# A change to a kernel

A Trainium2 kernel in raw Bass. Each change is traced through the code before it is run; then its result is given, and at the end why.

## The inputs

From the reference program:

~~~python
kernel_name = 'mk_early_fusion_embed_d1_tok_img768_r4_34a771'
~~~

The reference program's inputs, by name, type and shape:

~~~text
x: float32 [8, 3, 518, 518]
x_txt: int32 [8, 32]
L0_tok_conv_w: float32 [192, 3, 16, 16]
L0_tok_conv_b: float32 [192]
L0_tok_pos_table: float32 [1024, 192]
L0_txt_weight: float32 [192, 50257]
L0_attn_W_attn: float32 [192, 576]
L0_attn_b_attn: float32 [576]
L0_attn_P_q: float32 [192, 96]
L0_attn_P_k: float32 [192, 96]
L0_attn_P_v: float32 [192, 96]
L0_attn_W_back: float32 [96, 192]
L0_attn_W_proj: float32 [192, 192]
L0_attn_b_proj: float32 [192]
L0_ffn_w1: float32 [768, 192]
L0_ffn_g1: float32 [192]
L0_ffn_w2: float32 [192, 768]
L0_ffn_g2: float32 [768]
~~~

## The kernel

This version passes the check below. Parts that the changes do not touch are left out, as marked.

~~~python
from contextlib import ExitStack
import concourse.bass as bass
import numpy as np
from concourse import mybir
F32 = mybir.dt.float32
BF16 = mybir.dt.bfloat16
F16 = mybir.dt.float16
I32 = mybir.dt.int32
ALU = mybir.AluOpType
ACT = mybir.ActivationFunctionType
AX_X = mybir.AxisListType.X
P = 128
B, C_IN, IMG, PATCH = 8, 3, 518, 16
SIDE = IMG // PATCH
NPATCH = SIDE * SIDE
NTXT = 32
S = NPATCH + NTXT
D, DC, H = 192, 96, 12
HD = DC // H
DH = D // 2
DFF = 768
KC = C_IN * PATCH * PATCH
KT = KC // P
NT = NPATCH // P
NTT = NT + 1
GRP = 4
W = GRP * P
HALVES = NT // GRP
NGRP = B * HALVES
TXT_TILES = B * NTXT // P
NPART = 6
KROWS = NPART * HD
MROW = 96
KALL = MROW + 4
EXP_SHIFT = 10.375
VW = HD + 1
VP = 3
TOK = B * S
CT = TOK // P
FT = DFF // P
UPW = DFF // 2
NEG = -1.0e30
MAGIC = 1.5 * 2.0 ** 23
LN_EPS, RMS_EPS, Q_EPS = 1e-5, 1e-6, 1e-5
PARTS_Q = (0, 1, 2, 0, 1, 0)
PARTS_K = (0, 0, 0, 1, 1, 2)
def s2_chunks(j):
    left = S - P * j
    n = -(-left // 512)
    w = -(-left // (n * 32)) * 32
    return [(c * w, min(w, left - c * w)) for c in range(n)]
ORDER = range(NT, -1, -1)
CHUNKS = [(j, a, w) for j in ORDER for a, w in s2_chunks(j)]
NS2 = len(CHUNKS)
DONE_AT = [max(n for n, c in enumerate(CHUNKS) if c[0] == j) + 1 for j in range(NTT)]
POFF = [sum(S - P * i for i in range(j)) for j in range(NTT)]
PCOLS = POFF[NT] + NTXT
# ... lines 58 to 60 left out
BEHIND_AFTER = {0: (1,), 2: (0,)}
AV_AFTER = {5: (8, 7, 6), 7: (5,), 9: (4,), 11: (3,), 14: (2,)}
AV_OUT_AT = 3
MAXIMA_IN_AT = 13
RUNS = [(0, 512), (512, 512), (NPATCH, NTXT)]
POOL_CHUNKS = [n for n in range(NS2) if n % 2 == 0 and 0 < n < NS2 - 1]
DVE_CHUNKS = [n for n in range(NS2) if n not in POOL_CHUNKS]
def low_counts(n):
    back = 0 if n >= 0 else 1
    last = n + back * NS2
    return [sum(c <= last for c in chunks) - back * len(chunks) for chunks in (DVE_CHUNKS, POOL_CHUNKS)]
HEADS = B * H
CR = H * VW
RING2, RING3, RING5 = 2, 3, 5
SHARED = RING2 * KT * W + RING5 * 512 + PCOLS + RING2 * VP * S
CONSTANTS = 7
NSETUP = 16
SUM_STEPS = 13 + NT + 2
WEIGHT_STEPS = SUM_STEPS + 16
CGRP = 3
CG = CT // CGRP
TWO_PLACES = (0, 1, 0)
SINCE = (1, 3, 2)
NORM, QUANT = 7, 5
def early_fusion_kernel(nc, xT, idx, conv_w, conv_b, pos, emb, w_attn, p_q, p_k, p_v, w_back, w_proj, b_proj,
                        sum_rows, row_of_ones, w1, g1, w2, g2, out):
    q_dram = nc.dram_tensor("q_stacked", (B * DC, NPART, S), BF16, kind="Internal").ap()
    k_dram = nc.dram_tensor("k_stacked", (B * DC, NPART, S), BF16, kind="Internal").ap()
    v_dram = nc.dram_tensor("v_tiles", (B, H, P, NTT, VW, VP), BF16, kind="Internal").ap()
    c_dram = nc.dram_tensor("context", (HEADS, VW * VP, S), F32, kind="Internal").ap()
    h_dram = nc.dram_tensor("embedded", (B, S, D), F32, kind="Internal").ap()
    h2_dram = nc.dram_tensor("attended", (TOK, D), F32, kind="Internal").ap()
    with ExitStack() as ctx:
        def sb(name, shape, dt=F32):
            return ctx.enter_context(nc.sbuf_tensor(name, shape, dt))
        def sem(name):
            return ctx.enter_context(nc.semaphore(name))
        psum = ctx.enter_context(nc.psum_tensor("psum", [P, 8, 512], F32))
# ... lines 99 to 126 left out
        def region(shape, dt=F32):
            size = int(np.prod(shape)) * (1 if dt == F32 else 2) // (1 if dt == F32 else 4)
            at = taken[0]
            taken[0] += size
            assert taken[0] <= SHARED
            flat = shared[:, at:at + size]
            if dt != F32:
                flat = flat.bitcast(dt)
            if len(shape) == 1:
                return flat
            names = "abcd"[:len(shape)]
            return flat.rearrange(f"p ({' '.join(names)}) -> p {' '.join(names)}",
                                  **{name: size for name, size in zip(names[:-1], shape)})
# ... lines 140 to 160 left out
        av = sb("av", [96, RING3, 512])
        cx = region([RING2, VP, S])[0:CR]
        cxs = sb("cxs", [CR, S])
        sumrow = sb("sumrow", [CR, CR])
        rden = sb("rden", [CR, S])
        cxn = sb("cxn", [CR + 1, S])
        hB = sb("hB", [P, RING2, NTT, D])
        h2B = sb("h2B", [P, RING3, D])
        taken[0] = 0
        hC = region([RING3, CGRP, D])
        gl = region([CGRP, DFF])
# ... lines 172 to 188 left out
        setup_loaded = sem("setup_loaded")
# ... lines 190 to 210 left out
        lo_by_dve, lo_by_pool, av_step = sem("lo_by_dve"), sem("lo_by_pool"), sem("av_step")
        av_stored = [sem(f"av_stored{i}") for i in range(RING3)]
        batch_loaded = [sem("batch_loaded0"), sem("batch_loaded1")]
        cxs_step = sem("cxs_step")
        sums_done, rden_ready, cxn_ready = sem("sums_done"), sem("rden_ready"), sem("cxn_ready")
        proj_done, h2_ready = sem("proj_done"), sem("h2_ready")
        h2_stored = [sem(f"h2_stored{i}") for i in range(RING3)]
        hC_loaded = [sem(f"hC_loaded{i}") for i in range(RING3)]
        statsC_done, aggrC_done, centred, peak1_done = (sem("statsC_done"), sem("aggrC_done"), sem("centred"),
                                                        sem("peak1_done"))
# ... lines 221 to 229 left out
        def own_wait(eng):
            eng.sem_inc(waits_met, 1)
        def stage_c(eng, step):
            step(0, 0, 0)
            with eng.Fori(0, CG // RING3 - 1) as i:
                for m in range(RING3):
                    step(i * RING3 + m + 1, (m + 1) % RING3, i + (m + 1) // RING3)
            for g in range(CG - RING3, CG):
                step(g, g % RING3, g // RING3)
        def ahead(by, g, r, lap):
            return g + by, (r + by) % RING3, lap + (r + by) // RING3
        def left(g):
            return min(CG - 1 - g, 2) if isinstance(g, int) else 2
        def stage_b(head_step, eng):
            for k in range(RING3):
                head_step(k, k, 0, k == 0, False)
            with eng.Fori(1, HEADS // RING3 - 1) as i:
                for k in range(RING3):
                    head_step(i * RING3 + k, k, i, False, False)
            for k in range(RING3):
                head_step(HEADS - RING3 + k, k, HEADS // RING3 - 1, False, k == RING3 - 1)
        def v_part(part, tiles):
            return vA[:, :, 0:tiles, 0:HD, part].rearrange("p h t c -> p t h c")
        def v_psum(tiles):
            return vP[:, 0:tiles, :].rearrange("p t (h c) -> p t h c", h=H)
        def low_part(eng, n, j, a, w):
            rows = P if j < NT else NTXT
            cols = slice(POFF[j] + a, POFF[j] + a + w)
            return eng.tensor_tensor(wlo[0:rows, cols], w32[0:rows, n % RING5, 0:w], whi[0:rows, cols], ALU.subtract)
# ... lines 259 to 262 left out
        s1P = [psum[:, 2 * i:2 * i + 2, :].rearrange("p a b -> p (a b)") for i in range(RING2)]
        s2P = [psum[:, 4 + i, :] for i in range(RING3)]
        avP = psum[0:96, 7, :]
        sumsP = [psum[0:CR, 4 + i, 0:S // 3] for i in range(RING3)]
        projP = [psum[:, i, 0:D] for i in range(RING3)]
        x1TP = psum[0:DH, 0, 0:CGRP * P].bitcast(BF16).rearrange("p (a t) -> p a t", a=2)
        upP = [psum[:, 1 + 2 * i:3 + 2 * i, 0:UPW] for i in range(RING2)]
# ... lines 270 to 275 left out
        def _(sp):
            sp.dma_start(idx_sb[:], idx).then_inc(idx_loaded, 16)
            sp.dma_start(wat[:], w_attn).then_inc(setup_loaded, 16)
            sp.dma_start(pqkv[:, 0:2, :], p_q).then_inc(setup_loaded, 16)
            sp.dma_start(pqkv[:, 2:4, :], p_k).then_inc(setup_loaded, 16)
            sp.dma_start(pqkv[:, 4:6, :], p_v).then_inc(setup_loaded, 16)
            sp.dma_start(convw[:], conv_w).then_inc(setup_loaded, 16)
            sp.dma_start(xt[:, 0], xT[0]).then_inc(x_loaded[0], 16)
            sp.dma_start(posb[:], pos).then_inc(setup_loaded, 16)
            sp.dma_start(convb[:], conv_b.partition_broadcast(P)).then_inc(setup_loaded, 16)
            sp.dma_start(g1b[:], g1.partition_broadcast(P)).then_inc(setup_loaded, 16)
            sp.dma_start(g2b[:], g2.partition_broadcast(P)).then_inc(setup_loaded, 16)
            sp.dma_start(wbt[:], w_back).then_inc(setup_loaded, 16)
            sp.dma_start(wpj[:], w_proj).then_inc(setup_loaded, 16)
            sp.dma_start(wout[CR:CR + 1, :], b_proj).then_inc(setup_loaded, 16)
            sp.dma_start(sumrow[:], sum_rows).then_inc(setup_loaded, 16)
            sp.dma_start(cxn[CR:CR + 1, :], row_of_ones).then_inc(setup_loaded, 16)
            sp.dma_start(w1f[:], w1).then_inc(setup_loaded, 16)
            sp.dma_start(w2f[:], w2).then_inc(setup_loaded, 16)
            sp.dma_start(xt[:, 1], xT[1]).then_inc(x_loaded[1], 16)
            def store_group(g, b, half, tiles):
                lo, hi = half * W, half * W + W
                if b is None:
                    sp.wait_ge(h_ready, RING2 + NGRP * GRP + tiles)
                    for t in range(tiles):
                        for bb in range(GRP):
                            sp.dma_start(h_dram[GRP * t + bb, NPATCH:S, :],
                                         hA[NTXT * bb:NTXT * bb + NTXT, 0, t, :]).then_inc(h_stored[0], 16)
                else:
                    sp.wait_ge(h_ready, g * GRP + RING2 + tiles)
# ... lines 306 to 328 left out
            def batch_stores(b, prefetch):
                for half in range(HALVES):
                    g = b * HALVES + half
                    if prefetch:
                        sp.wait_ge(conv_done, g * GRP + GRP)
                        sp.dma_start(xt[:, half], xT[bass.ds(g + RING2, 1)].rearrange("a p k t -> (a p) k t")
                                     ).then_inc(x_loaded[half], 16)
                    store_group(g, b, half, GRP)
# ... lines 337 to 344 left out
            def load_head(seq, k):
                for ring, dram in ((qs, q_dram), (ks, k_dram)):
                    sp.dma_start(ring[0:KROWS, k, :], dram[bass.ds(seq * HD, HD)].rearrange("r s t -> (r s) t")
                                 ).then_inc(qkv_loaded[k], 16)
                v_head = v_dram.rearrange("b h p t c v -> (b h) p t (c v)")[bass.ds(seq, 1)]
                sp.dma_start(vs[:, k, 0:NT, :], v_head[:, :, 0:NT].rearrange("a p t c -> (a p) t c")
                             ).then_inc(qkv_loaded[k], 16)
                sp.dma_start(vs[0:NTXT, k, NT, :], v_head[:, 0:NTXT, NT].rearrange("a p c -> (a p) c")
                             ).then_inc(qkv_loaded[k], 16)
            for k in range(RING3):
                load_head(k, k)
            def head_io(seq, k, lap, first, last):
                sp.wait_ge(av_read, seq + 2)
                for r, (q0, w) in enumerate(RUNS):
                    sp.dma_start(c_dram[bass.ds(seq, 1), :, q0:q0 + w].rearrange("a r t -> (a r) t"),
                                 av[32 * r:32 * r + VW * VP, k, 0:w]).then_inc(av_stored[k], 16)
                if not isinstance(seq, int) or seq < HEADS - RING3:
                    load_head(seq + RING3, k)
            stage_b(head_io, sp)
            for k in range(RING3):
                sp.wait_ge(av_stored[k], 48 * (1 + HEADS // RING3))
            def load_batch(b, k):
                sp.dma_start(cx[:, k], c_dram[bass.ds(b * H, H)].rearrange("h (r v) t -> (h r) v t", v=VP)
                             ).then_inc(batch_loaded[k], 16)
                sp.dma_start(hB[:, k, 0:NT, :],
                             h_dram[bass.ds(b, 1), 0:NPATCH, :].rearrange("a (t p) d -> (a p) t d", p=P)
                             ).then_inc(batch_loaded[k], 16)
                sp.dma_start(hB[0:NTXT, k, NT, :], h_dram[bass.ds(b, 1), NPATCH:S, :].rearrange("a t d -> (a t) d")
                             ).then_inc(batch_loaded[k], 16)
            def store_batch(b, k, more):
                for t in range(NTT):
                    rows = P if t < NT else NTXT
                    sp.wait_ge(h2_ready, b * NTT + t + 1 + RING3)
                    sp.dma_start(h2_dram[bass.ds(b * S + t * P, rows), :],
                                 h2B[0:rows, t % RING3, :]).then_inc(h2_stored[t % RING3], 16)
                if more:
                    load_batch(b + RING2, k)
            for k in range(RING2):
                load_batch(k, k)
            with sp.Fori(0, B // RING2 - 1) as i:
                for k in range(RING2):
                    store_batch(i * RING2 + k, k, True)
            for k in range(RING2):
                store_batch(B - RING2 + k, k, False)
            for k in range(RING3):
                sp.wait_ge(h2_stored[k], 16 * (1 + B * NTT // RING3))
            def load_group(rows, r):
                sp.dma_start(hC[:, r], h2_dram[rows, :].rearrange("(k p) d -> p k d", p=P)).then_inc(hC_loaded[r], 16)
            for g in range(RING3):
                load_group(slice(g * CGRP * P, (g + 1) * CGRP * P), g)
            def group_io(g, r, lap):
                sp.wait_ge(out_done, g * CGRP + 2 * CGRP)
                rows = slice(g * CGRP * P, (g + 1) * CGRP * P) if isinstance(g, int) else bass.ds(g * (CGRP * P), CGRP * P)
                sp.dma_start(out[rows, :].rearrange("(k p) d -> p k d", p=P), oC[:, r]).then_inc(out_stored[r], 16)
                if not isinstance(g, int) or g < CG - RING3:
                    load_group(bass.ds((g + RING3) * (CGRP * P), CGRP * P), r)
# ... lines 401 to 404 left out
        def _(pool):
            for s, n in ((h_ready, RING2), (h_stored[0], 16), (h_stored[1], 16), (zT_done, 1), (zT_copied, 2), (v_done, 1),
                         (rest_ready, 2), (v_copied, 1), (qk_stored, 16 * 2 * NPART), (v_stored, 16),
                         (s1_read, RING2), (maxT_in, 2), (exp_done, RING3), (av_read, 1), *((q, 48) for q in av_stored), (av_step, NTT),
                         (lo_by_dve, RING5), (lo_by_pool, RING5), (sums_done, 3), (rden_ready, 3), (cxn_ready, 3), (proj_done, NTT), (h2_ready, RING3), *((q, 16) for q in h2_stored),
                         *((q, 16) for q in out_stored), (x1T_done, 1), (x1T_copied, 1), (gelu_done, CGRP), (squared, 1),
                         (scaled, CGRP), (rms2_step, 2), (ints2, RING3 * CGRP), (x2T_done, CGRP), (x2T_copied, CGRP),
                         (out_done, CGRP)):
# ... lines 413 to 416 left out
            nc.gpsimd.memset(halfneg[:], -0.5).then_inc(const_step, 1)
            pool.wait_ge(const_step, 4)
            nc.gpsimd.affine_select(out=ident[:], in_=ident[:], compare_op=ALU.not_equal, fill=1.0, base=0,
                                    pattern=[[-1, P]], channel_multiplier=1).then_inc(const_step, 1)
# ... lines 421 to 429 left out
            def rstd_group(g, tiles):
                pool.wait_ge(aggr_done, g + 1)
                own_wait(pool)
                nc.gpsimd.tensor_scalar(veA[:, 0:tiles], mvA[:, 0:tiles, 1], LN_EPS, None, ALU.add
                                        ).then_inc(eps_added, 1)
                pool.wait_ge(eps_added, g + 1)
                nc.gpsimd.tensor_tensor(rsA[:, 0:tiles], veA[:, 0:tiles], halfneg[:, 0:tiles], ALU.pow
                                        ).then_inc(rstd_ready, 1)
            with pool.Fori(0, NGRP) as g:
                rstd_group(g, GRP)
            rstd_group(NGRP, TXT_TILES)
            def low_parts(seq, k, lap, first, last):
                for m, n in enumerate(POOL_CHUNKS):
                    j, a, w = CHUNKS[n]
                    pool.wait_ge(exp_done, seq * NS2 + n + 1 + RING3)
                    low_part(nc.gpsimd, n, j, a, w).then_inc(lo_by_pool, 1)
            stage_b(low_parts, pool)
            def sum_parts(b, k, lap):
                pool.wait_ge(batch_loaded[k], lap * 48 + 48)
                pool.wait_ge(cxn_ready, b * 3 + 3)
                nc.gpsimd.tensor_tensor(cxs[:], cx[:, k, 0, :], cx[:, k, 1, :], ALU.add).then_inc(cxs_step, 1)
                pool.wait_ge(cxs_step, b * 2 + 1)
                nc.gpsimd.tensor_tensor(cxs[:], cxs[:], cx[:, k, 2, :], ALU.add).then_inc(cxs_step, 1)
            with pool.Fori(0, B // RING2) as i:
                for k in range(RING2):
                    sum_parts(i * RING2 + k, k, i)
            def norm_group(g):
                def link(m, ins):
                    ins.then_inc(norm_step, 1)
                    pool.wait_ge(norm_step, g * NORM + m + 1)
                var = mvC[:, :, 1]
                pool.wait_ge(aggrC_done, g + 1)
                own_wait(pool)
                link(0, nc.gpsimd.tensor_scalar(nC[:, 0], var, LN_EPS, None, ALU.add))
                link(1, nc.gpsimd.tensor_tensor(nC[:, 1], nC[:, 0], halfneg[:, 0:CGRP], ALU.pow))
# ... lines 465 to 483 left out
            def norms(g, r, lap):
                if left(g):
                    g1, r1, lap1 = ahead(1, g, r, lap)
                    hidden_group(g1, r1, left(g) > 1)
# ... lines 488 to 491 left out
        def _(act):
            def group_a(g, tiles):
                cols = tiles * P
                act.wait_ge(zT_done, g + 2)
                act.wait_ge(v_done, g + 1)
                for a in range(2):
                    nc.scalar.copy(zT[0:DH, a, 0:cols], zTP[a][:, 0:cols]).then_inc(zT_copied, 1)
                act.wait_ge(qk_stored, g * (16 * 2 * NPART) + 16 * 2 * NPART)
                for which in range(2):
                    act.wait_ge(qk_done, g * 2 + which + 1)
                    nc.scalar.copy(split[:, which, 0, 0:cols], qkP[which][:, 0:cols]).then_inc(hi_ready, 1)
                act.wait_ge(v_done, g + 2)
                act.wait_ge(v_stored, g * 16 + 16)
                nc.scalar.copy(v_part(0, tiles), v_psum(tiles)).then_inc(vhi_ready, 1)
            act.wait_ge(weights_step, WEIGHT_STEPS)
            with act.Fori(0, NGRP) as g:
                group_a(g, GRP)
            group_a(NGRP, TXT_TILES)
            def maxima_in(seq, k):
                act.wait_ge(maxT_done, seq * 2 + 1)
                nc.scalar.copy(qs[MROW:MROW + 3, k, 0:NPATCH], s1P[0][MROW:MROW + 3, :]).then_inc(maxT_in, 1)
                act.wait_ge(maxT_done, seq * 2 + 2)
                nc.scalar.copy(qs[MROW:MROW + 3, k, NPATCH:S], s1P[1][MROW:MROW + 3, 0:NTXT]).then_inc(maxT_in, 1)
            def av_out(seq, k, lap):
                act.wait_ge(av_step, seq * NTT + NTT + NTT)
                act.wait_ge(av_stored[k], lap * 48 + 48)
                nc.scalar.copy(av[:, k, :], avP).then_inc(av_read, 1)
            def exps(seq, k, lap, first, last):
                for n, (j, a, w) in enumerate(CHUNKS):
                    rows = P if j < NT else NTXT
# ... lines 522 to 539 left out
            def hidden_group(g):
                act.wait_ge(x1T_done, g + 2)
                nc.scalar.copy(x1T, x1TP).then_inc(x1T_copied, 1)
                act.wait_ge(quant_step[0], g * QUANT + QUANT)
                for k in range(CGRP):
                    n = g * CGRP + k
                    act.wait_ge(up_done, n + 1)
                    act.wait_ge(scaled, n + 1)
                    nc.scalar.activation(gl[:, k, :].rearrange("p (a f) -> p a f", a=2), upP[TWO_PLACES[k]], ACT.Gelu,
                                         scale=qC[:, 0, 4, k:k + 1]).then_inc(gelu_done, 1)
            def square(g, k):
                n = g * CGRP + k
                act.wait_ge(gelu_done, n + 1 + CGRP)
                act.wait_ge(squared, n + 1)
                if k == 0:
                    act.wait_ge(rms2_step, g * 2 + 2)
                nc.scalar.activation(sq, gl[:, k, :], ACT.Square, accum_out=sumsq[:, k:k + 1]).then_inc(squared, 1)
            def hidden_and_down(g, r, lap):
                if left(g):
                    hidden_group(g + 1)
                for k in range(CGRP):
                    act.wait_ge(x2T_done, g * CGRP + k + 1 + CGRP)
                    nc.scalar.copy(x2T[:, k], x2TP[TWO_PLACES[k]]).then_inc(x2T_copied, 1)
                    if left(g):
                        square(g + 1, k)
# ... lines 565 to 569 left out
        def _(dve):
            count = [0]
            def link(ins):
                count[0] += 1
                ins.then_inc(weights_step, 1)
                dve.wait_ge(weights_step, count[0])
# ... lines 576 to 625 left out
            def normalise_group(g, half, tiles):
                dve.wait_ge(rstd_ready, g + 1)
                dve.wait_ge(zT_done, g + 1)
                for t in range(tiles):
                    nc.vector.tensor_scalar(zA[:, t, :], hA[:, half, t, :], mvA[:, t, 0:1], rsA[:, t:t + 1],
                                            ALU.subtract, ALU.mult).then_inc(z_ready, 1)
# ... lines 632 to 668 left out
            def maxima(seq, uses):
                for u in uses:
                    i, k0, w = S1_USES[u]
                    rows = P if i < NT else NTXT
                    col = i + (k0 > 0)
                    dve.wait_ge(s1_done, seq * NS1 + u + 1)
                    nc.vector.tensor_reduce(nmax[0:rows, col:col + 1], s1P[u % RING2][0:rows, 0:w], AX_X, ALU.max,
                                            negate=True).then_inc(s1_read, 1)
            def split_maxima(seq):
                dve.wait_ge(s1_read, seq * NS1 + NS1 + RING2)
                nc.vector.tensor_tensor(nmax[0:NTXT, NT:NTT], nmax[0:NTXT, NT:NTT], nmax[0:NTXT, NTT:NTT + 1], ALU.min
                                        ).then_inc(parts_step, 1)
                dve.wait_ge(parts_step, seq * 4 + 1)
                nc.vector.tensor_copy(nmparts[:, :, 0], nmax[:, 0:NTT]).then_inc(parts_step, 1)
                dve.wait_ge(parts_step, seq * 4 + 2)
                nc.vector.tensor_tensor(nmrest[:], nmax[:, 0:NTT], nmparts[:, :, 0], ALU.subtract).then_inc(parts_step, 1)
                dve.wait_ge(parts_step, seq * 4 + 3)
                nc.vector.tensor_copy(nmparts[:, :, 1], nmrest[:]).then_inc(parts_step, 1)
                dve.wait_ge(parts_step, seq * 4 + 4)
                nc.vector.tensor_tensor(nmparts[:, :, 2], nmrest[:], nmparts[:, :, 1], ALU.subtract
                                        ).then_inc(parts_ready, 1)
            def weights_and_maxima(seq, k, lap, first, last):
                for n in range(NS2 + 1):
                    uses = S1_AFTER.get(n, ())
                    if not last:
                        maxima(seq + 1, uses)
                        if NS1 - 1 in uses:
                            split_maxima(seq + 1)
                    if n - 1 in DVE_CHUNKS:
                        j, a, w = CHUNKS[n - 1]
                        dve.wait_ge(exp_done, seq * NS2 + n + RING3)
                        low_part(nc.vector, n - 1, j, a, w).then_inc(lo_by_dve, 1)
            maxima(0, range(NS1))
            split_maxima(0)
            stage_b(weights_and_maxima, dve)
            def normalise(b, k, lap):
                for c in range(3):
                    n = b * 3 + c
                    cols = slice(c * (S // 3), (c + 1) * (S // 3))
                    dve.wait_ge(sums_done, n + 1 + 3)
                    nc.vector.reciprocal(rden[:, cols], sumsP[c]).then_inc(rden_ready, 1)
                    dve.wait_ge(rden_ready, n + 1 + 3)
                    if c == 0:
                        dve.wait_ge(proj_done, b * NTT + NTT)
                    nc.vector.tensor_tensor(cxn[0:CR, cols], cxs[:, cols], rden[:, cols], ALU.mult
                                            ).then_inc(cxn_ready, 1)
                for t in range(NTT):
                    n = b * NTT + t
                    rows = P if t < NT else NTXT
                    dve.wait_ge(proj_done, n + 1 + NTT)
                    dve.wait_ge(h2_stored[t % RING3], (b * (NTT // RING3) + t // RING3) * 16 + 16)
                    nc.vector.tensor_tensor(h2B[0:rows, t % RING3, :], projP[t % RING3][0:rows], hB[0:rows, k, t, :], ALU.add
                                            ).then_inc(h2_ready, 1)
            with dve.Fori(0, B // RING2) as i:
                for k in range(RING2):
                    dve.wait_ge(batch_loaded[k], i * 48 + 48)
                    normalise(i * RING2 + k, k, i)
            def centre_group(g, r, lap):
                dve.wait_ge(hC_loaded[r], lap * 16 + 16)
                for k in range(CGRP):
                    nc.vector.bn_stats(bnC[:, k, :], hC[:, r, k, :]).then_inc(statsC_done, 1)
                for k in range(CGRP):
                    dve.wait_ge(statsC_done, g * CGRP + k + 1)
                    own_wait(dve)
                    last = nc.vector.bn_aggr(mvC[:, k, :], bnC[:, k, :])
                last.then_inc(aggrC_done, 1)
                dve.wait_ge(aggrC_done, g + 1)
                for k in range(CGRP):
                    nc.vector.scalar_tensor_tensor(out=uC[:, k, :], in0=hC[:, r, k, :], scalar=mvC[:, k, 0:1], in1=g1b[:],
                                                   op0=ALU.subtract, op1=ALU.mult).then_inc(centred, 1)
                for k in range(CGRP):
                    dve.wait_ge(centred, g * CGRP + k + 1)
                    nc.vector.tensor_reduce(peak1[:, k:k + 1], uC[:, k, :], AX_X, ALU.max, apply_absolute_value=True
                                            ).then_inc(peak1_done, 1)
            def scales(g, which, peak, factor):
                q = qC[:, which]
                def link(m, ins):
                    ins.then_inc(quant_step[which], 1)
                    dve.wait_ge(quant_step[which], g * QUANT + m + 1)
                link(0, nc.vector.tensor_tensor(q[:, 0], peak, factor, ALU.mult))
                link(1, nc.vector.tensor_scalar(q[:, 1], q[:, 0], Q_EPS, None, ALU.max))
                link(2, nc.vector.reciprocal(q[:, 2], q[:, 1]))
                link(3, nc.vector.scalar_tensor_tensor(out=q[:, 3], in0=q[:, 2], scalar=127.0, in1=factor,
                                                       op0=ALU.mult, op1=ALU.mult))
                nc.vector.tensor_scalar(q[:, 4], q[:, 1], wdq[:, which:which + 1], None, ALU.mult
                                        ).then_inc(quant_step[which], 1)
            def integers_of_tokens(g):
                dve.wait_ge(peak1_done, g * CGRP + CGRP)
                dve.wait_ge(norm_step, g * NORM + NORM)
                scales(g, 0, peak1[:], nC[:, 6])
                for k in range(CGRP):
                    nc.vector.tensor_scalar(tC[:, k, :], uC[:, k, :], qC[:, 0, 3, k:k + 1], MAGIC, ALU.mult, ALU.add
                                            ).then_inc(shifted1, 1)
                dve.wait_ge(x1T_done, g + 1)
                for k in range(CGRP):
                    dve.wait_ge(shifted1, g * CGRP + k + 1)
                    nc.vector.tensor_scalar(xqC[:, k, :], tC[:, k, :], MAGIC, None, ALU.subtract).then_inc(ints1, 1)
            def integers_of_hidden(g, r):
                dve.wait_ge(peak2_done, g * CGRP + CGRP)
                dve.wait_ge(rms2_step, g * 2 + 2 + 2)
                scales(g, 1, peak2[:], rms2[:, r])
                for k in range(CGRP):
                    nc.vector.tensor_scalar(uF[:, r, k, :], uF[:, r, k, :], qC[:, 1, 3, k:k + 1], MAGIC, ALU.mult, ALU.add
                                            ).then_inc(shifted2, 1)
                for k in range(CGRP):
                    dve.wait_ge(shifted2, g * CGRP + k + 1)
                    dve.wait_ge(x2T_done, g * CGRP + k + 1)
                    nc.vector.tensor_scalar(xqF[:, k, :], uF[:, r, k, :], MAGIC, None, ALU.subtract).then_inc(ints2, 1)
            def output_group(g, r, lap):
                dve.wait_ge(out_stored[r], lap * 16 + 16)
                dve.wait_ge(quant_step[1], g * QUANT + QUANT)
                for k in range(CGRP):
                    dve.wait_ge(down_done, g * CGRP + max(k + 1, 2))
                    nc.vector.scalar_tensor_tensor(out=oC[:, r, k, :], in0=downP[k], scalar=qC[:, 1, 4, k:k + 1],
                                                   in1=hC[:, r, k, :], op0=ALU.mult, op1=ALU.add).then_inc(out_done, 1)
            def peaks_of_hidden(g, r):
                for k in range(CGRP):
                    dve.wait_ge(scaled, g * CGRP + k + 1 + CGRP)
                    nc.vector.tensor_reduce(peak2[:, k:k + 1], uF[:, r, k, :], AX_X, ALU.max, apply_absolute_value=True
                                            ).then_inc(peak2_done, 1)
            def quantise(g, r, lap):
                if left(g):
                    integers_of_tokens(g + 1)
                integers_of_hidden(g, r)
                if left(g) > 1:
                    centre_group(*ahead(2, g, r, lap))
                if left(g):
                    peaks_of_hidden(g + 1, (r + 1) % RING3)
                output_group(g, r, lap)
# ... lines 798 to 803 left out
        def _(pe):
            mm = nc.tensor.matmul
            pe.wait_ge(setup_loaded, 16 * NSETUP)
            for a in range(2):
                for m in range(3):
# ... lines 809 to 814 left out
            mm(wsumP[:, 0:1], ones[0:DH, :], wsum[0:DH, 0:1], start=True, stop=True)
            mm(wsumP[:, 1:2], ones[:], wsum[:, 1:2], start=True, stop=True).then_inc(folded, 1)
            pe.wait_ge(weights_step, WEIGHT_STEPS)
            pe.wait_ge(const_step, CONSTANTS)
            def convolve_group(g, half, lap):
                n0 = g * GRP
                pe.wait_ge(x_loaded[half], lap * 16 + 16)
                for t in range(GRP):
                    pe.wait_ge(h_ready, n0 + t + 1)
                    for k in range(KT):
                        last = mm(convP[t % RING2], xt[:, half, k, t * P:t * P + P], convw[:, k, :],
                                  start=k == 0, stop=k == KT - 1)
                    last.then_inc(conv_done, 1)
            def qkv_group(g, tiles):
                n0 = g * GRP
                pe.wait_ge(zT_copied, g * 2 + 2)
                for t in range(tiles):
                    pe.wait_ge(z_ready, n0 + t + 1)
                    for a in range(2):
                        last = nc.tensor.transpose(zTP[a][:, t * P:t * P + P], zA[:, t, a * DH:a * DH + DH], identf[:])
                last.then_inc(zT_done, 1)
                cols = tiles * P
                pe.wait_ge(zT_copied, g * 2 + 4)
                for which in range(2):
                    pe.wait_ge(rest_ready, g * 2 + which + 1)
                    for a in range(2):
                        last = mm(qkP[which][:, 0:cols], wqkv[0:DH + a, a, which, :], zT[0:DH + a, a, 0:cols],
                                  start=a == 0, stop=a == 1)
                    last.then_inc(qk_done, 1)
                pe.wait_ge(v_copied, g + 1)
                for t in range(tiles):
                    for a in range(2):
                        last = mm(vP[:, t, :], zT[0:DH + a, a, t * P:t * P + P], wqkv[0:DH + a, a, 2, :],
                                  start=a == 0, stop=a == 1)
                last.then_inc(v_done, 1)
            convolve_group(0, 0, 0)
            with pe.Fori(0, B - 1) as b:
                for half in range(HALVES):
                    g = b * HALVES + half
                    convolve_group(g + 1, 1 - half, b + half)
                    qkv_group(g, GRP)
            convolve_group(NGRP - 1, 1, B - 1)
            for g in range(NGRP - HALVES, NGRP):
                qkv_group(g, GRP)
            qkv_group(NGRP, TXT_TILES)
            def row_scores(seq, par, u):
                i, k0, w = S1_USES[u]
                rows = P if i < NT else NTXT
                place = s1P[u % RING2]
                pe.wait_ge(s1_read, seq * NS1 + u + 1)
                if u < RING2:
                    pe.wait_ge(maxT_in, seq * 2 + u + 1)
                if rows < P:
                    own_wait(pe)
                diag = P * i - k0 if i < NT or k0 else None
                for c in range(0, w, 512):
                    cw = min(512, w - c)
                    last = mm(place[0:rows, c:c + cw], qs[0:MROW, par, P * i:P * i + rows],
                              ks[0:MROW, par, k0 + c:k0 + c + cw], start=True, stop=True, skip_group_check=True)
                    if diag is not None and c <= diag < c + cw:
                        last = mm(place[0:rows, diag:diag + rows], tri[0:rows, 0:rows], ident[0:rows, 0:rows],
                                  start=False, stop=True, skip_group_check=True)
                last.then_inc(s1_done, 1)
            def maxima_as_rows(seq):
                pe.wait_ge(parts_ready, seq + 1)
                for t in range(NT):
                    last = mm(s1P[0][MROW:MROW + 3, P * t:P * t + P], nmparts[:, t, :], ident[:], start=True, stop=True)
                last.then_inc(maxT_done, 1)
                mm(s1P[1][MROW:MROW + 3, 0:NTXT], nmparts[0:NTXT, NT, :], ident[0:NTXT, 0:NTXT], start=True, stop=True
                   ).then_inc(maxT_done, 1)
# ... lines 885 to 935 left out
            maxima_as_rows(0)
            stage_b(scores_and_products, pe)
            def project(b, k, lap):
                pe.wait_ge(cxs_step, b * 2 + 2)
                for c in range(3):
                    n = b * 3 + c
                    pe.wait_ge(rden_ready, n + 1)
                    mm(sumsP[c], sumrow[:], cxs[:, c * (S // 3):(c + 1) * (S // 3)], start=True, stop=True
                       ).then_inc(sums_done, 1)
                pe.wait_ge(cxn_ready, b * 3 + 3 + 3)
                for t in range(NTT):
                    n = b * NTT + t
                    rows = P if t < NT else NTXT
                    pe.wait_ge(h2_ready, n + 1)
                    mm(projP[t % RING3][0:rows], cxn[:, P * t:P * t + rows], wout[:], start=True, stop=True
                       ).then_inc(proj_done, 1)
            with pe.Fori(0, B // RING2) as i:
                for k in range(RING2):
                    project(i * RING2 + k, k, i)
            pe.wait_ge(h2_ready, B * NTT + RING3)
            def up_group(g):
                pe.wait_ge(x1T_copied, g + 1)
# ... lines 958 to 970 left out
            def down_tile(g, k):
                n = g * CGRP + k
                pe.wait_ge(x2T_copied, n + 1 + CGRP)
                if k == 0:
                    pe.wait_ge(out_done, g * CGRP + 2)
                if k == 2:
                    pe.wait_ge(out_done, g * CGRP + CGRP)
                    if left(g):
                        pe.wait_ge(gelu_done, (g + 2) * CGRP + CGRP)
                for f in range(FT):
                    last = mm(downP[k], x2T[:, k, f, :], w2q[:, f, :], start=f == 0, stop=f == FT - 1)
                last.then_inc(down_done, 1)
# ... lines 983 to 997 left out
def kernel(**inputs):
    import concourse.bacc as bacc
    from concourse.bass_utils import run_bass_kernel_spmd
    a = {name: np.asarray(value) for name, value in inputs.items()}
    def tiles(x, rows):
        return np.ascontiguousarray(x.reshape(x.shape[0] // rows, rows, -1).transpose(1, 0, 2))
    side = SIDE * PATCH
    patches = a["x"][:, :, :side, :side].reshape(B, C_IN, SIDE, PATCH, SIDE, PATCH)
    patches = patches.transpose(1, 3, 5, 0, 2, 4).reshape(KT, P, NGRP, W)
    pos_ids = patch_positions()
    w_back = np.zeros((D, H, VW), np.float32)
    w_back[:, :, 0:HD] = a["L0_attn_W_back"].T.reshape(D, H, HD)
    sum_rows = np.zeros((H, VW, H, VW), np.float32)
    for h in range(H):
        sum_rows[h, HD, h, :] = 1.0
    sum_rows = sum_rows.reshape(CR, CR)
    arrays = {
        "xT": np.ascontiguousarray(patches.transpose(2, 1, 0, 3)),
        "idx": np.ascontiguousarray(a["x_txt"].reshape(TXT_TILES, P).T),
# ... lines 1017 to 1024 left out
        "w_back": tiles(w_back.reshape(D, CR), DH),
        "w_proj": tiles(a["L0_attn_W_proj"], DH),
        "b_proj": a["L0_attn_b_proj"].reshape(1, D),
        "sum_rows": sum_rows,
        "row_of_ones": np.ones((1, S), np.float32),
        "w1": tiles(a["L0_ffn_w1"].T, DH),
        "g1": a["L0_ffn_g1"],
        "w2": tiles(a["L0_ffn_w2"].T, P),
# ... lines 1033 to 1035 left out
    args = [nc.dram_tensor(f"in_{name}", x.shape, mybir.dt.from_np(x.dtype), kind="ExternalInput").ap()
            for name, x in arrays.items()]
    args.append(nc.dram_tensor("out_tokens", (TOK, D), F32, kind="ExternalOutput").ap())
# ... lines 1039 to 1041 left out
def patch_positions():
    boundaries = np.arange(1.0 / SIDE, 1.0, 1.0 / SIDE, dtype=np.float32)
    frac = np.arange(0.0, 1.0 - 1e-06, 1.0 / SIDE, dtype=np.float32)
    at = np.searchsorted(boundaries, frac, side="right")
    return (at[:, None] * SIDE + at).reshape(-1)
~~~

## The check

Each version is built for the chip and then run in the instruction-level simulator with its race detector on. The run must end, and the outputs must be finite and agree with the reference within bounds. A version can fail by a data race, a semaphore race, a deadlock, NaN or inf, wrong values, a read of memory that it has not written, or a refusal by the build. The simulator fills memory that was never written with NaN and refuses most reads of bytes that still belong to an earlier tile. The race detector takes semaphore waits and drains, with what follows from them, as order. Queue order serves between TensorE's matmuls and transposes, except in the row-tile case below; on another engine it does not order a compute instruction's write after an earlier compute instruction's read, whatever the distance. It also counts as data races, when nothing orders them, two engines on one PSUM bank and 32-partition quadrant, reads included; two matmuls from different row tiles of one tiling mode into one bank and quadrant; and two Pool instructions in which different Q7 cores both read or both write the same 16 partitions, the cores being counted from each operand's start partition. A wait on an engine's compute instruction covers its earlier compute instructions. Most reads of SBUF or PSUM bytes last written under another tensor's name are refused, padding included.

## Change 1, to the kernel above

~~~diff
--- before.py
+++ after.py
@@ -83,7 +83,7 @@
 SINCE = (1, 3, 2)
 NORM, QUANT = 7, 5
 def early_fusion_kernel(nc, xT, idx, conv_w, conv_b, pos, emb, w_attn, p_q, p_k, p_v, w_back, w_proj, b_proj,
-                        sum_rows, row_of_ones, w1, g1, w2, g2, out):
+                        spread_rows, row_of_ones, w1, g1, w2, g2, out):
     q_dram = nc.dram_tensor("q_stacked", (B * DC, NPART, S), BF16, kind="Internal").ap()
     k_dram = nc.dram_tensor("k_stacked", (B * DC, NPART, S), BF16, kind="Internal").ap()
     v_dram = nc.dram_tensor("v_tiles", (B, H, P, NTT, VW, VP), BF16, kind="Internal").ap()
@@ -161,11 +161,11 @@
         av = sb("av", [96, RING3, 512])
         cx = region([RING2, VP, S])[0:CR]
         cxs = sb("cxs", [CR, S])
-        sumrow = sb("sumrow", [CR, CR])
-        rden = sb("rden", [CR, S])
+        sums = sb("sums", [HEADS, S])
+        rsums = sb("rsums", [HEADS, S])
+        spread = sb("spread", [HEADS, B, CR])
         cxn = sb("cxn", [CR + 1, S])
         hB = sb("hB", [P, RING2, NTT, D])
-        h2B = sb("h2B", [P, RING3, D])
         taken[0] = 0
         hC = region([RING3, CGRP, D])
         gl = region([CGRP, DFF])
@@ -212,9 +212,10 @@
         av_stored = [sem(f"av_stored{i}") for i in range(RING3)]
         batch_loaded = [sem("batch_loaded0"), sem("batch_loaded1")]
         cxs_step = sem("cxs_step")
-        sums_done, rden_ready, cxn_ready = sem("sums_done"), sem("rden_ready"), sem("cxn_ready")
+        sums_loaded, rsums_ready = sem("sums_loaded"), sem("rsums_ready")
+        spread_done, cxn_ready = sem("spread_done"), sem("cxn_ready")
         proj_done, h2_ready = sem("proj_done"), sem("h2_ready")
-        h2_stored = [sem(f"h2_stored{i}") for i in range(RING3)]
+        h2_stored = [sem(f"h2_stored{i}") for i in range(RING2)]
         hC_loaded = [sem(f"hC_loaded{i}") for i in range(RING3)]
         statsC_done, aggrC_done, centred, peak1_done = (sem("statsC_done"), sem("aggrC_done"), sem("centred"),
                                                         sem("peak1_done"))
@@ -263,7 +264,7 @@
         s1P = [psum[:, 2 * i:2 * i + 2, :].rearrange("p a b -> p (a b)") for i in range(RING2)]
         s2P = [psum[:, 4 + i, :] for i in range(RING3)]
         avP = psum[0:96, 7, :]
-        sumsP = [psum[0:CR, 4 + i, 0:S // 3] for i in range(RING3)]
+        spreadP = [psum[0:CR, 4 + i, 0:S // 3] for i in range(RING3)]
         projP = [psum[:, i, 0:D] for i in range(RING3)]
         x1TP = psum[0:DH, 0, 0:CGRP * P].bitcast(BF16).rearrange("p (a t) -> p a t", a=2)
         upP = [psum[:, 1 + 2 * i:3 + 2 * i, 0:UPW] for i in range(RING2)]
@@ -288,7 +289,7 @@
             sp.dma_start(wbt[:], w_back).then_inc(setup_loaded, 16)
             sp.dma_start(wpj[:], w_proj).then_inc(setup_loaded, 16)
             sp.dma_start(wout[CR:CR + 1, :], b_proj).then_inc(setup_loaded, 16)
-            sp.dma_start(sumrow[:], sum_rows).then_inc(setup_loaded, 16)
+            sp.dma_start(spread[:], spread_rows).then_inc(setup_loaded, 16)
             sp.dma_start(cxn[CR:CR + 1, :], row_of_ones).then_inc(setup_loaded, 16)
             sp.dma_start(w1f[:], w1).then_inc(setup_loaded, 16)
             sp.dma_start(w2f[:], w2).then_inc(setup_loaded, 16)
@@ -363,6 +364,7 @@
             stage_b(head_io, sp)
             for k in range(RING3):
                 sp.wait_ge(av_stored[k], 48 * (1 + HEADS // RING3))
+            sp.dma_start(sums[:], c_dram[:, HD * VP, :]).then_inc(sums_loaded, 16)
             def load_batch(b, k):
                 sp.dma_start(cx[:, k], c_dram[bass.ds(b * H, H)].rearrange("h (r v) t -> (h r) v t", v=VP)
                              ).then_inc(batch_loaded[k], 16)
@@ -371,23 +373,26 @@
                              ).then_inc(batch_loaded[k], 16)
                 sp.dma_start(hB[0:NTXT, k, NT, :], h_dram[bass.ds(b, 1), NPATCH:S, :].rearrange("a t d -> (a t) d")
                              ).then_inc(batch_loaded[k], 16)
-            def store_batch(b, k, more):
-                for t in range(NTT):
-                    rows = P if t < NT else NTXT
-                    sp.wait_ge(h2_ready, b * NTT + t + 1 + RING3)
-                    sp.dma_start(h2_dram[bass.ds(b * S + t * P, rows), :],
-                                 h2B[0:rows, t % RING3, :]).then_inc(h2_stored[t % RING3], 16)
+            def store_batch(b, k, lap, more):
+                sp.wait_ge(h2_ready, b * NTT + NTT + RING3)
+                rows = b * S
+                image = slice(rows, rows + NPATCH) if isinstance(b, int) else bass.ds(rows, NPATCH)
+                text = slice(rows + NPATCH, rows + S) if isinstance(b, int) else bass.ds(rows + NPATCH, NTXT)
+                sp.dma_start(h2_dram[image, :].rearrange("(t p) d -> p t d", p=P), hB[:, k, 0:NT, :]
+                             ).then_inc(h2_stored[k], 16)
+                sp.dma_start(h2_dram[text, :], hB[0:NTXT, k, NT, :]).then_inc(h2_stored[k], 16)
                 if more:
+                    sp.wait_ge(h2_stored[k], lap * 32 + 32)
                     load_batch(b + RING2, k)
             for k in range(RING2):
                 load_batch(k, k)
             with sp.Fori(0, B // RING2 - 1) as i:
                 for k in range(RING2):
-                    store_batch(i * RING2 + k, k, True)
+                    store_batch(i * RING2 + k, k, i, True)
             for k in range(RING2):
-                store_batch(B - RING2 + k, k, False)
-            for k in range(RING3):
-                sp.wait_ge(h2_stored[k], 16 * (1 + B * NTT // RING3))
+                store_batch(B - RING2 + k, k, B // RING2 - 1, False)
+            for k in range(RING2):
+                sp.wait_ge(h2_stored[k], 32 * (B // RING2))
             def load_group(rows, r):
                 sp.dma_start(hC[:, r], h2_dram[rows, :].rearrange("(k p) d -> p k d", p=P)).then_inc(hC_loaded[r], 16)
             for g in range(RING3):
@@ -406,7 +411,7 @@
             for s, n in ((h_ready, RING2), (h_stored[0], 16), (h_stored[1], 16), (zT_done, 1), (zT_copied, 2), (v_done, 1),
                          (rest_ready, 2), (v_copied, 1), (qk_stored, 16 * 2 * NPART), (v_stored, 16),
                          (s1_read, RING2), (maxT_in, 2), (exp_done, RING3), (av_read, 1), *((q, 48) for q in av_stored), (av_step, NTT),
-                         (lo_by_dve, RING5), (lo_by_pool, RING5), (sums_done, 3), (rden_ready, 3), (cxn_ready, 3), (proj_done, NTT), (h2_ready, RING3), *((q, 16) for q in h2_stored),
+                         (lo_by_dve, RING5), (lo_by_pool, RING5), (cxn_ready, 3), (proj_done, NTT), (h2_ready, RING3),
                          *((q, 16) for q in out_stored), (x1T_done, 1), (x1T_copied, 1), (gelu_done, CGRP), (squared, 1),
                          (scaled, CGRP), (rms2_step, 2), (ints2, RING3 * CGRP), (x2T_done, CGRP), (x2T_copied, CGRP),
                          (out_done, CGRP)):
@@ -504,7 +509,8 @@
                 act.wait_ge(v_stored, g * 16 + 16)
                 nc.scalar.copy(v_part(0, tiles), v_psum(tiles)).then_inc(vhi_ready, 1)
             act.wait_ge(weights_step, WEIGHT_STEPS)
-            with act.Fori(0, NGRP) as g:
+            group_a(0, GRP)
+            with act.Fori(1, NGRP) as g:
                 group_a(g, GRP)
             group_a(NGRP, TXT_TILES)
             def maxima_in(seq, k):
@@ -702,23 +708,22 @@
             split_maxima(0)
             stage_b(weights_and_maxima, dve)
             def normalise(b, k, lap):
+                dve.wait_ge(cxs_step, b * 2 + 2)
                 for c in range(3):
                     n = b * 3 + c
                     cols = slice(c * (S // 3), (c + 1) * (S // 3))
-                    dve.wait_ge(sums_done, n + 1 + 3)
-                    nc.vector.reciprocal(rden[:, cols], sumsP[c]).then_inc(rden_ready, 1)
-                    dve.wait_ge(rden_ready, n + 1 + 3)
+                    dve.wait_ge(spread_done, n + 1)
                     if c == 0:
                         dve.wait_ge(proj_done, b * NTT + NTT)
-                    nc.vector.tensor_tensor(cxn[0:CR, cols], cxs[:, cols], rden[:, cols], ALU.mult
-                                            ).then_inc(cxn_ready, 1)
+                    nc.vector.tensor_tensor(cxn[0:CR, cols], cxs[:, cols], spreadP[c], ALU.mult).then_inc(cxn_ready, 1)
                 for t in range(NTT):
                     n = b * NTT + t
                     rows = P if t < NT else NTXT
                     dve.wait_ge(proj_done, n + 1 + NTT)
-                    dve.wait_ge(h2_stored[t % RING3], (b * (NTT // RING3) + t // RING3) * 16 + 16)
-                    nc.vector.tensor_tensor(h2B[0:rows, t % RING3, :], projP[t % RING3][0:rows], hB[0:rows, k, t, :], ALU.add
+                    nc.vector.tensor_tensor(hB[0:rows, k, t, :], projP[t % RING3][0:rows], hB[0:rows, k, t, :], ALU.add
                                             ).then_inc(h2_ready, 1)
+            dve.wait_ge(sums_loaded, 16)
+            nc.vector.reciprocal(rsums[:], sums[:]).then_inc(rsums_ready, 1)
             with dve.Fori(0, B // RING2) as i:
                 for k in range(RING2):
                     dve.wait_ge(batch_loaded[k], i * 48 + 48)
@@ -816,16 +821,16 @@
             mm(wsumP[:, 1:2], ones[:], wsum[:, 1:2], start=True, stop=True).then_inc(folded, 1)
             pe.wait_ge(weights_step, WEIGHT_STEPS)
             pe.wait_ge(const_step, CONSTANTS)
-            def convolve_group(g, half, lap):
+            def convolve_tiles(g, half, lap, tiles):
                 n0 = g * GRP
                 pe.wait_ge(x_loaded[half], lap * 16 + 16)
-                for t in range(GRP):
+                for t in tiles:
                     pe.wait_ge(h_ready, n0 + t + 1)
                     for k in range(KT):
                         last = mm(convP[t % RING2], xt[:, half, k, t * P:t * P + P], convw[:, k, :],
                                   start=k == 0, stop=k == KT - 1)
                     last.then_inc(conv_done, 1)
-            def qkv_group(g, tiles):
+            def qkv_group(g, tiles, following=None):
                 n0 = g * GRP
                 pe.wait_ge(zT_copied, g * 2 + 2)
                 for t in range(tiles):
@@ -833,6 +838,8 @@
                     for a in range(2):
                         last = nc.tensor.transpose(zTP[a][:, t * P:t * P + P], zA[:, t, a * DH:a * DH + DH], identf[:])
                 last.then_inc(zT_done, 1)
+                if following:
+                    convolve_tiles(*following, range(GRP - 1, GRP))
                 cols = tiles * P
                 pe.wait_ge(zT_copied, g * 2 + 4)
                 for which in range(2):
@@ -847,15 +854,16 @@
                         last = mm(vP[:, t, :], zT[0:DH + a, a, t * P:t * P + P], wqkv[0:DH + a, a, 2, :],
                                   start=a == 0, stop=a == 1)
                 last.then_inc(v_done, 1)
-            convolve_group(0, 0, 0)
+            def convolve_and_qkv(g, following):
+                convolve_tiles(*following, range(GRP - 1))
+                qkv_group(g, GRP, following)
+            convolve_tiles(0, 0, 0, range(GRP))
             with pe.Fori(0, B - 1) as b:
                 for half in range(HALVES):
                     g = b * HALVES + half
-                    convolve_group(g + 1, 1 - half, b + half)
-                    qkv_group(g, GRP)
-            convolve_group(NGRP - 1, 1, B - 1)
-            for g in range(NGRP - HALVES, NGRP):
-                qkv_group(g, GRP)
+                    convolve_and_qkv(g, (g + 1, 1 - half, b + half))
+            convolve_and_qkv(NGRP - HALVES, (NGRP - 1, 1, B - 1))
+            qkv_group(NGRP - 1, GRP)
             qkv_group(NGRP, TXT_TILES)
             def row_scores(seq, par, u):
                 i, k0, w = S1_USES[u]
@@ -936,12 +944,12 @@
             maxima_as_rows(0)
             stage_b(scores_and_products, pe)
             def project(b, k, lap):
-                pe.wait_ge(cxs_step, b * 2 + 2)
                 for c in range(3):
                     n = b * 3 + c
-                    pe.wait_ge(rden_ready, n + 1)
-                    mm(sumsP[c], sumrow[:], cxs[:, c * (S // 3):(c + 1) * (S // 3)], start=True, stop=True
-                       ).then_inc(sums_done, 1)
+                    pe.wait_ge(cxn_ready, n + 1)
+                    mm(spreadP[c], spread[:, b, :] if isinstance(b, int) else spread[:, bass.ds(b, 1), :]
+                       .rearrange("p a c -> p (a c)"), rsums[:, c * (S // 3):(c + 1) * (S // 3)], start=True, stop=True
+                       ).then_inc(spread_done, 1)
                 pe.wait_ge(cxn_ready, b * 3 + 3 + 3)
                 for t in range(NTT):
                     n = b * NTT + t
@@ -949,6 +957,7 @@
                     pe.wait_ge(h2_ready, n + 1)
                     mm(projP[t % RING3][0:rows], cxn[:, P * t:P * t + rows], wout[:], start=True, stop=True
                        ).then_inc(proj_done, 1)
+            pe.wait_ge(rsums_ready, 1)
             with pe.Fori(0, B // RING2) as i:
                 for k in range(RING2):
                     project(i * RING2 + k, k, i)
@@ -1007,10 +1016,11 @@
     pos_ids = patch_positions()
     w_back = np.zeros((D, H, VW), np.float32)
     w_back[:, :, 0:HD] = a["L0_attn_W_back"].T.reshape(D, H, HD)
-    sum_rows = np.zeros((H, VW, H, VW), np.float32)
-    for h in range(H):
-        sum_rows[h, HD, h, :] = 1.0
-    sum_rows = sum_rows.reshape(CR, CR)
+    spread_rows = np.zeros((B, H, B, H, VW), np.float32)
+    for b in range(B):
+        for h in range(H):
+            spread_rows[b, h, b, h, :] = 1.0
+    spread_rows = spread_rows.reshape(HEADS, B, CR)
     arrays = {
         "xT": np.ascontiguousarray(patches.transpose(2, 1, 0, 3)),
         "idx": np.ascontiguousarray(a["x_txt"].reshape(TXT_TILES, P).T),
@@ -1025,7 +1035,7 @@
         "w_back": tiles(w_back.reshape(D, CR), DH),
         "w_proj": tiles(a["L0_attn_W_proj"], DH),
         "b_proj": a["L0_attn_b_proj"].reshape(1, D),
-        "sum_rows": sum_rows,
+        "spread_rows": spread_rows,
         "row_of_ones": np.ones((1, S), np.float32),
         "w1": tiles(a["L0_ffn_w1"].T, DH),
         "g1": a["L0_ffn_g1"],
~~~

### Trace

1. Hunks in order.
- Signature: `sum_rows` becomes `spread_rows`.
- SBUF: `sumrow`, `rden`, `h2B` go; `sums`, `rsums` [96,1056] and `spread` [96,8,108] come.
- Semaphores: `sums_done`, `rden_ready` and one `h2_stored` go; `sums_loaded`, `rsums_ready`, `spread_done` come.
- PSUM: `sumsP` is renamed `spreadP`, banks 4 to 6, 352 columns.
- SP: setup load of `spread`, one load of `sums`, `store_batch` rewritten with two DMAs from `hB`.
- Pool: initial counts for the removed semaphores go.
- ACT: `group_a(0)` is peeled.
- DVE: `normalise` reads `spreadP`, writes `hB` in place; one reciprocal before the loop.
- PE: the fourth convolution tile moves behind the transposes; `project` multiplies `spread` by `rsums`.
- Host: `spread_rows` array.

2. Setup count. The DMAs on `setup_loaded` are still wat, three of pqkv, convw, posb, convb, g1b, g2b, wbt, wpj, wout, spread, cxn, w1f, w2f: 16, equal to `NSETUP`. PE waits `16 * NSETUP` before anything, so `spread` has landed before its first read. Host shape (B,H,B,H,VW) reshapes to (96,8,108), the shape of the tile.

3. Space. Removed bytes per partition: 432 + 4224 + 2304 = 6960. Added: 4224 + 4224 + 3456 = 11904. Growth is 4944 B. Several allocations are left out, so the total cannot be formed. The semaphore total is unchanged: three out, three in.

4. Is `sums` the right data? `c_dram[:, HD * VP, :]` is row 24, which under `"h (r v) t"` is r = 8, v = 0. The removed code used the sum of v = 0, 1, 2 at r = 8. These agree if the ones column has only a first part, as splitting 1.0 gives; its fill and `times_v` are left out. The load follows `wait_ge(av_stored[k], 48 * 33)` for all three slots, that is 48 initial plus 32 heads of 48 each, so every row of `c_dram` has landed. All 96 partitions are written before `dve.wait_ge(sums_loaded, 16)` lets the reciprocal read.

5. Arithmetic of the spread. For batch b, column m = (h, v), the stationary has 1.0 only at partition b*12+h. The product is `rsums[b*12+h, col]`, the other terms being 0 times a finite reciprocal. K = 96, M = 108, N = 352 fp32 = 1408 B, inside one 2 KiB bank. That `c_dram` head index is b*12+h follows from `bass.ds(b * H, H)`. The result matches the earlier reciprocal of the spread sum. `spread[:, bass.ds(b, 1), :]` only moves the free offset and dim 0 stays the partition, so it is a legal operand shape.

6. Are PSUM banks 4 to 6 free at the first spread? The old wait on `cxs_step` is gone. Now `pe.wait_ge(rsums_ready, 1)` follows DVE's reciprocal, which follows `sums_loaded`, which SP issues after the `av_stored` waits and the last `wait_ge(av_read, 97)`. The last `av_read` comes from ACT's copy of head 95 after its exps, since that copy needs all products. DVE's stage-B reads precede its reciprocal. Closed for banks 0 to 7.

7. Reuse of `spreadP`. b = 0: waits on `cxn_ready` 1, 2, 3, met by the initial 3. b = 1: waits 4, 5, 6; 4 means DVE finished reading `spreadP[0]` of b = 0. b = 7: 22 to 24, likewise. DVE waits `spread_done` n+1, from 1 with no initial count, and `rsums_ready` has none either: 1 to 24 match 24 matmuls. DVE reads bank 4 while PE may write bank 5, never one bank.

8. `cxs` and `cxn`. Pool writes `cxs` twice per batch, DVE now waits `cxs_step` 2b+2 directly: 2, 4, ..., 16. Pool's next overwrite waits `cxn_ready` 3b+3, meaning the previous three multiplies ended; PE no longer reads `cxs`. `cxn` is rewritten after `proj_done` 9b+9, where 9 is initial, so batch b-1's nine projections have read it. The multiply has one PSUM input, which VectorE allows.

9. `hB` in place. DVE enters after `batch_loaded[k]` i*48+48. Input and output patterns are identical, so each element is read and then replaced. Projection bank reuse: n = 3 waits `h2_ready` 4, 3 initial plus one add; n = 9 waits 10, covering n = 6, the last user of bank 0. SP waits 9b+9+3, 12 for b = 0 and 75 for b = 7, so all nine tiles are added.

10. Refill of `hB`. Two DMAs give 32 per visit. i = 0 waits 32, i = 1 waits 64, i = 2 waits 96, tails reach 128, equal to `32 * (B // RING2)`. The full count means both reads finished, as the Trainium skill's DMA page holds (an intermediate value tells nothing). The load of b+2 also overwrites `cx[:, k]`; Pool's reads precede `cxs_step`, then `cxn_ready`, PE, `h2_ready`. Closed. Batches 2 to 7 are loaded once each, and the image rows "(t p) d" match the loading pattern. Stage C loads begin after both full counts, so `h2_dram` has landed.

11. Does moving convolution tile 3 create a cycle? New PE order: conv(g+1) tiles 0 to 2, transposes(g), conv(g+1) tile 3, qk(g), v(g). Tile 3 waits `h_ready` 4g+8, i.e. 4g+6 embedded tiles. Transposes(g) need `z_ready` from DVE. If DVE embedded all of g+1 before `normalise_group(g)`, it would wait for ever. The DVE order is left out. However, `mvA` and `rsA` have no half index, and `normalise_group(g)` reads `mvA`; statistics of g+1 written before that would spoil it. That points to normalise(g) before the embedding of g+1, with the split of g after it. Under that order z_ready(g) comes first, the transposes run, tile 3 is released by embedded tiles 0 and 1 of g+1, and no cycle arises.

12. Other waits around the move. Transposes(g) wait `zT_copied` 2g+2, from ACT's copies of g-1. ACT's next copy needs `zT_done` g+2 and `v_done` g+1, both earlier work. SP's refill waits `conv_done` 4g+4, now posted later but needing nothing from that refill: group g+1's input was issued in SP's iteration g-1. At g = 0, x[1] comes from setup; `x_loaded` laps b+half match the old arguments. Tail: conv 15 split around transposes 14, then groups 15 and 16; 64 tiles in all. `convP[1]` for tile 3 follows its h_ready wait, and its bank numbers are left out.

13. ACT peel. g = 0 with integers waits the same values as before, and `Fori(1, NGRP)` covers 1 to 15. Sixteen groups, unchanged.

14. Weighing. No printed line yields a fault. The riskiest new access is the in-place `hB` tile being stored and refilled, closed by `sp.wait_ge(h2_stored[k], lap * 32 + 32)`. Residual doubts are the unseen DVE order in step 11, which would give a deadlock, and 4944 more bytes of SBUF. The forecast is that the version passes.

Verdict before the run: it passes the check (chance of passing: 80 in 100).

### Result

The version was refused by the build.

~~~text
AssertionError: a register-held lhsT / LDWEIGHTS address is not supported with float32 operands
  line 1049, in kernel: early_fusion_kernel(nc, *args)
  line 808, in early_fusion_kernel: @block.tensor
  line 963, in _: project(i * RING2 + k, k, i)
  line 950, in project: mm(spreadP[c], spread[:, b, :] if isinstance(b, int) else spread[:, bass.ds(b, 1), :]
~~~

## Trying a fix

The message says that a matmul with float32 operands has its stationary operand at an address held in a register, and names the `mm(spreadP[c], ...)` of `project`. PE calls `project(i * RING2 + k, k, i)` inside `with pe.Fori(0, B // RING2) as i:`, so `b` is no integer and the slice `spread[:, bass.ds(b, 1), :]` gives an offset known only at run time. `spread` and `rsums` are allocated with the default F32. Step 5 judged only the partition rule. The removed `sumrow[:]` had a fixed address; the new operand set the fault off. One repair is to give each of the eight batches a fixed address. Batch selection sits in the stationary operand, so plain Python loops over the same calls supply it without another buffer or copy. The other printed stationary operands, such as `cxn`, `zT` and `xt`, use fixed slots or columns.

~~~diff
--- before.py
+++ after.py
@@ -959,5 +959,5 @@
                        ).then_inc(proj_done, 1)
             pe.wait_ge(rsums_ready, 1)
-            with pe.Fori(0, B // RING2) as i:
+            for i in range(B // RING2):
                 for k in range(RING2):
                     project(i * RING2 + k, k, i)
~~~

`b` is now 0 to 7 as a plain integer, so `spread[:, b, :]` is taken and every float32 stationary address is fixed. The unrolled stream holds 8 * (3 + 9) = 96 matmuls and keeps all wait values and increments, while the other engines keep their loops. The build had reached this PE call, so the SBUF allocations passed. A race or deadlock in the moved convolution tile, whose neighbours are partly left out, is the main remaining risk. Chance of passing: 87 in 100.

The patched version passed the check.

The patch cures the fault for the check. The run confirms that fixed stationary addresses suffice and that the change's waits and reused buffers pass; the patched version was not run on a chip. No run tested the moved convolution tile or the in-place `hB` alone. The patch gives up PE's hardware loop here and leaves the `bass.ds` branch dead. Copying each batch's slice to a fixed buffer, with its own waits, should keep the loop.

## Why change 1 failed

This build takes a float32 stationary operand only at an address fixed when the program is built. The rule comes from the assertion; it depends on the operand's role and dtype, not on its shape. Before the change, `project` used its loop variable only in wait counts, and the summing matrix was one whole tile shared by all batches, so no stationary address there depended on the batch.

On a chip. The build refuses this version, so no program exists and nothing reaches a chip.

The trace in hindsight. Step 5 went wrong. It said of `spread[:, bass.ds(b, 1), :]` that it "only moves the free offset and dim 0 stays the partition, so it is a legal operand shape". That tested the partition rule alone and assumed that any operand legal in shape may also have a run-time address. Neither the operand's role nor its dtype was tested.

The printed code gave both facts: `sb(name, shape, dt=F32)` makes `spread` float32, and the `isinstance(b, int)` branch is an open sign that `b` can be a register value. The matmuls printed before the change take their stationary operands at offsets fixed in Python; `qs[0:MROW, par, ...]` likely does too, as the caller that sets `par` is left out. The restriction itself is worded by the message.

The recounts in steps 2, 7 and 10 hold, but none bears on operand addressing. Step 14 carried the error on: its "No printed line yields a fault" is false, since the `mm(spreadP[c], ...)` line does, and it ranked the `hB` reuse as the riskiest new access. Its doubts, the deadlock of step 11 and the larger SBUF total, did not come true: the patched version passed with both parts of the change in place.

To carry over. When a change indexes a matmul's lhsT by a variable of a hardware loop, check the operand's dtype as well as its shape: this build refuses a register-held stationary address with float32 operands. Check whether a Python-unrolled loop or ring index would make the address static there.
